# A change to a kernel

A Trainium2 kernel in raw Bass. Each change is traced through the code before it is run; then its result is given, and at the end why.

## The inputs

From the reference program:

~~~python
kernel_name = 'mk_adaln_ffn_d1_seqx_r4_637a3e'
_drawn_inputs = setup_inputs
def setup_inputs(seed: int=0):
    np.random.seed(seed)
    _w = jnp.asarray
    def _rec_inputs():
        import jax
        import jax.numpy as jnp
        _rk = jax.random.key(seed)
        x = -0.000125 + 0.9999 * jax.random.normal(jax.random.fold_in(_rk, 1), (32, 64, 256), jnp.float32)
        _lenS = 64 - jax.random.randint(jax.random.fold_in(_rk, 7), (32,), 0, max(1, 64 // 4) + 1, jnp.int32)
        _lenS2 = 64 - jax.random.randint(jax.random.fold_in(_rk, 8), (32,), 0, max(1, 64 // 4) + 1, jnp.int32)
        cond_1024 = jax.random.uniform(jax.random.fold_in(_rk, 11), (32, 256), jnp.float32, 0.0, 0.999927)
        return (x, cond_1024)
    x, cond_1024 = _rec_inputs()
    def _L0_cond_setup():
        import jax, jax.numpy as jnp
        import numpy as np
        DT = 0.001
        key = jax.random.key(seed)
        k1, k2 = jax.random.split(key)
        inputs = jax.random.normal(k1, (16, 512, 256), dtype=jnp.float32)
        initial_state = jax.random.uniform(k2, (16, 256), dtype=jnp.float32)
        return {'inputs': inputs, 'initial_state': initial_state}
    _L0_cond_all = _L0_cond_setup()
    _L0_cond_in = {k: v for k, v in _L0_cond_all.items() if k in ()}
    del _L0_cond_all
    def _L0_ffn_setup():
        import jax, jax.numpy as jnp
        import numpy as np
        HID, FFN, E, K = (256, 1024, 8, 2)
        CAP_FACTOR = 1.25
        key = jax.random.key(seed)
        k1, k2, k3, k4 = jax.random.split(key, 4)
        B, T = (4, 512)
        x = jax.random.normal(k1, (B, T, HID), dtype=jnp.float32)
        router_w = jax.random.normal(k2, (E, HID), dtype=jnp.float32) * 0.02
        w1 = jax.random.normal(k3, (E, HID, FFN), dtype=jnp.float32) * 0.02
        w2 = jax.random.normal(k4, (E, FFN, HID), dtype=jnp.float32) * 0.02
        return {'x': x, 'router_w': router_w, 'w1': w1, 'w2': w2}
    _L0_ffn_all = _L0_ffn_setup()
    _L0_ffn_in = {k: v for k, v in _L0_ffn_all.items() if k in ('router_w', 'w1', 'w2')}
    del _L0_ffn_all
    return {'x': x, 'cond_1024': cond_1024, 'L0_ffn_router_w': _L0_ffn_in['router_w'], 'L0_ffn_w1': _L0_ffn_in['w1'], 'L0_ffn_w2': _L0_ffn_in['w2']}
def setup_inputs(seed=0):
    import zlib
    import numpy as np
    out = dict(_drawn_inputs(seed))
    spreads = {}
    factors = {}
    for name, (base, spread) in spreads.items():
        noise = np.random.default_rng([zlib.crc32(name.encode()), seed]).standard_normal(out[name].shape)
        drawn = base * np.exp(spread * noise) if base else spread * noise
        out[name] = jnp.asarray(drawn.astype(out[name].dtype))
    for name, factor in factors.items():
        out[name] = (out[name] * factor).astype(out[name].dtype)
    return out
~~~

## The kernel

This version passes the check below. Parts that the changes do not touch are left out, as marked.

~~~python
from contextlib import ExitStack
import concourse.bass as bass
import numpy as np
from concourse import mybir
F32 = mybir.dt.float32
F32R = mybir.dt.float32r
BF16 = mybir.dt.bfloat16
I32 = mybir.dt.int32
U32 = mybir.dt.uint32
ALU = mybir.AluOpType
ACT = mybir.ActivationFunctionType
AX_X = mybir.AxisListType.X
P = 128
DT = np.float32(0.001)
SPIKE = float(np.float32(1.0) / DT)
TOP_K = 2
CAP_FACTOR = 1.25
HALF_ULP = 2.0 ** -25
RUN_MAX = 0.49
FAR = 4096.0
def adaln_ffn_kernel(nc, x, cond, router_w, w1, w2, out):
    B, T, H = x.shape
    E, _, FFN = w1.shape
    N = B * T
    TILES = N // P
    BPT = P // T
    KC = H // P
    FC = FFN // P
    CH = FC // 2
    CAP = max(1, int(CAP_FACTOR * N / E * TOP_K))
    ST = 2
    SLOTS = ST * P
    PAIRS = P
    HALF = PAIRS // 2
    EVENTS = P
    JM = 8
    D = E // 2
    MI = 3
    LIST = 2 * JM
    FINE = 2.0 ** -17
    X_MAX = RUN_MAX / (T * float(DT)) - 0.05
    WARM_START = 8
    WARM = (4, 4, 4, 6)
    WARM_MID = (3, 6, 3, 3, 2, 3)
    XG = TILES // 2
    SIGN_GROUPS = (1, 3, 5, 6)
    PLAIN_GROUPS = tuple(g for g in range(XG) if g not in SIGN_GROUPS)
    GW = 2 * H
    x_tiles = x.rearrange("(j h) t c -> (h t) j c", h=BPT)
    out_tiles = out.rearrange("(j h) t c -> (h t) j c", h=BPT)
    out_rows = out.rearrange("b t c -> (b t) c")
    x_in_rows = x.rearrange("b t c -> (b t) c")
    w1_rows = w1.rearrange("e h f -> (e h) f")
    with ExitStack() as ctx:
        def sb(name, shape, dt=F32):
            return ctx.enter_context(nc.sbuf_tensor(name, shape, dt))
        def psum(name, shape, dt=F32):
            return ctx.enter_context(nc.psum_tensor(name, shape, dt))
        def sem(name):
            return ctx.enter_context(nc.semaphore(name))
        cum_seq = sb("cum_seq", [P, P])
        cum_tile = sb("cum_tile", [P, P], BF16)
        zone = sb("zone", [P, P + B - 2], BF16)
        zone_half = sb("zone_half", [P, P + B - 2], BF16)
        tri = sb("tri", [2 * B, 2, 2, B])
        head_row = sb("head_row", [1, P], BF16)
        slot_neg = sb("slot_neg", [P, ST])
        channel_row = sb("channel_row", [1, H], BF16)
        fine_row = sb("fine_row", [1, H], BF16)
        middle_row = sb("middle_row", [1, H], BF16)
        list_no = sb("list_no", [2 * B, LIST])
        above = sb("above", [P, 1])
        ones_b = sb("ones_b", [P, P], BF16)
        odd_from = sb("odd_from", [P, 2 * E], BF16)
        ident = sb("ident", [P, P])
        ident_b = sb("ident_b", [P, P], BF16)
        none_b = sb("none_b", [P, E], BF16)
        ident3 = sb("ident3", [3 * B, B], BF16)
        slot1 = sb("slot1", [P, SLOTS], BF16)
        slot_no = sb("slot_no", [P, ST])
        first_two = sb("first_two", [P, TOP_K * E])
        desc = sb("desc", [P, E])
        cond3 = sb("cond3", [3 * B, H])
        theta = sb("theta", [3 * B, H])
        theta_r = sb("theta_r", [3 * B, H])
        theta_mid = sb("theta_mid", [3 * B, H], BF16)
        theta3 = sb("theta3", [3 * B, H], BF16)
        in_range = sb("in_range", [3 * B, H])
        spread = sb("spread", [3 * B, B, T], BF16)
        router_rows = sb("router_rows", [E, H])
        routerT = sb("routerT", [P, KC, E])
        router_s = sb("router_s", [P, KC, E])
        router_r = sb("router_r", [P, KC, E])
        router3 = sb("router3", [P, 3, KC, E], BF16)
        x_sb = sb("x_sb", [P, TILES, H])
        RING = 4
        rate = sb("rate", [P, RING, 2, H])
        spare_sb = sb("spare_sb", [P, TILES, H])
        zero1 = sb("zero1", [P, 1])
        floors = sb("floors", [P, RING, 2, H], BF16)
        cum_r = sb("cum_r", [P, P], F32R)
        x_hi = sb("x_hi", [P, RING, 2, H], F32R)
        x_lo = sb("x_lo", [P, RING, 2, H], F32R)
# ... lines 104 to 150 left out
        PI = 4
# ... lines 152 to 154 left out
        spare_theta = spare_sb[:, :, :].rearrange("p j c -> p (j c)")
        ev_pair = sb("ev_pair", [P, D, PAIRS])
        map_got = sb("map_got", [P, D, MI])
        pair_map = sb("pair_map", [P, ST, E, HALF], BF16)
        w1_index = sb("w1_index", [P, D], I32)
        w1_got = sb("w1_got", [P, D, FFN])
        w2_sb = sb("w2_sb", [P, E, FC, H])
        hT = spare_theta[:, 0:2 * FC * PAIRS].rearrange(
            "p (d f n) -> p d f n", d=2, f=FC)
        y = rate[:, 0, :, :]
        y_hi = sb("y_hi", [PAIRS, 2, H], F32R)
        y_lo = sb("y_lo", [PAIRS, 2, H], F32R)
        pairs = sb("pairs", [PAIRS, D, PI])
        pair_a = sb("pair_a", [PAIRS, D])
        pair_gate = sb("pair_gate", [PAIRS, D])
        to_out = sb("to_out", [PAIRS, D, SLOTS], F32R)
        ffn_out = floors[:, 0:2, :, :].rearrange("p a b c -> p (a b c)").bitcast(F32).rearrange(
            "p (t c) -> p t c", t=ST)
# ... lines 173 to 175 left out
        NV = 1 + 1 + 2 + 2 * ST * E + ST * TOP_K
# ... lines 177 to 202 left out
        GQ = 4
        NQ = TILES // GQ
        V = 28
# ... lines 206 to 210 left out
        g_w2 = w2_flat[:, size:2 * size].rearrange("p (s f c) -> p s f c", s=2, f=FC)
        g_h = w1_got[:, :, :].rearrange("p d f -> p (d f)").rearrange("p (f n) -> p f n", f=FC)
        g_acc = x_sb
        bank = [psum(f"bank{i}", [P, 512]) for i in range(8)]
# ... lines 215 to 232 left out
        zone_set = sem("zone_set")
        x_seen = sem("x_seen")
        cums = sem("cums")
        floored = sem("floored")
        signed = sem("signed")
        weighed = sem("weighed")
        events_set = sem("events_set")
        window_set = sem("window_set")
        positions_set = sem("positions_set")
        levels_set = sem("levels_set")
        offsets = sem("offsets")
        counts_set = sem("counts_set")
        more_set = sem("more_set")
        lists_set = sem("lists_set")
        fetched = sem("fetched")
        fetched_more = sem("fetched_more")
        level_rows = sem("level_rows")
        spiked = sem("spiked")
        spiked2 = sem("spiked2")
        level_set = sem("level_set")
        apart_set = sem("apart_set")
        turned_s = sem("turned_s")
        spikesT_out = sem("spikesT_out")
        spikesT_out2 = sem("spikesT_out2")
        info_set = sem("info_set")
        lead_set = sem("lead_set")
        lead_mats = sem("lead_mats")
        lead_ones_set = sem("lead_ones_set")
        lead_counts = sem("lead_counts")
        far_set = sem("far_set")
        far_in = sem("far_in")
        inactive_set = sem("inactive_set")
        limit_set = sem("limit_set")
        logits = sem("logits")
        shift_set = sem("shift_set")
        exps = sem("exps")
        chose = sem("chose")
        ranked = sem("ranked")
        routes = sem("routes")
        placed = sem("placed")
        placed2 = sem("placed2")
        channels_set = sem("channels_set")
        pairs_set = sem("pairs_set")
        maps_set = sem("maps_set")
        info_set2 = sem("info_set2")
        mapped = sem("mapped")
        map_out = sem("map_out")
        combined = sem("combined")
        out_set = sem("out_set")
        rows_clear = sem("rows_clear")
        index_set = sem("index_set")
        rows_in = sem("rows_in")
        y_ready = sem("y_ready")
        pairs_mapped = sem("pairs_mapped")
        few_in = sem("few_in")
        indexed = sem("indexed")
        pair_mm = sem("pair_mm")
        paired = sem("paired")
        w1_in = [sem(f"w1_in{i}") for i in range(D)]
        h_ready = sem("h_ready")
        h_done = sem("h_done")
        y_set = sem("y_set")
        y_hi_set = sem("y_hi_set")
        y_lo_set = sem("y_lo_set")
        added = sem("added")
        summed_up = sem("summed_up")
        verdict_mm = sem("verdict_mm")
        verdict_set = sem("verdict_set")
        warm_set = sem("warm_set")
        warmed = sem("warmed")
        turned = sem("turned")
        turned_out = sem("turned_out")
        gx_in = sem("gx_in")
        g_vec = sem("g_vec")
        g_rates = sem("g_rates")
        g_cums = sem("g_cums")
        g_xts = sem("g_xts")
        g_logits = sem("g_logits")
        g_max = sem("g_max")
        g_exps = sem("g_exps")
        g_hot = sem("g_hot")
        g_ranks = sem("g_ranks")
        g_routed = sem("g_routed")
        w_in = [sem("w_in0"), sem("w_in1")]
        h_mm = sem("h_mm")
        h_act = sem("h_act")
        y_mm = sem("y_mm")
        y_add = sem("y_add")
        out_done = sem("out_done")
        CUM = [bank[i] for i in (0, 1, 2, 6)]
        q4_ps = bank[3][:, 0:H]
        q_ps = bank[3][0:B, 0:H]
        q_act_ps = bank[3][B:2 * B, 0:H]
        offset_ps = bank[4][0:2 * B, 0:1]
        end_ps = bank[4][0:2 * B, 1:2]
        list_ps = bank[5][:, 64:64 + ST * (2 * LIST + 1)].rearrange("p (t i) -> p t i", t=ST)
        more_ps = bank[7][:, 32:32 + ST * 2 * LIST].rearrange("p (t q i) -> p t q i", t=ST, q=2)
        levels_ps = [bank[k][:, 0:H] for k in (0, 3)]
        turned_ps = [bank[k][:, 0:KC * P].rearrange("p (k s) -> p k s", k=KC) for k in (1, 6)]
        lead_ps = bank[3][:, 0:ST]
        logit_s = bank[7][:, 0:ST * E].rearrange("p (t e) -> p t e", t=ST)
        rank_ps_s = bank[5][:, 0:ST * 2 * E].rearrange("p (t e) -> p t e", t=ST)
        pair_place_ps = bank[4][:, 128:128 + ST * E].rearrange("p (t e) -> p t e", t=ST)
        event_place_ps = bank[5][:, 160:160 + ST * E].rearrange("p (t e) -> p t e", t=ST)
        pair_ps = bank[0][:, 32:32 + PI * D].rearrange("p (d i) -> p d i", d=D)
        verdict_ps = bank[6][0:1, 0:1]
        MAP = [bank[i][:, 0:MI] for i in (0, 1, 6, 7)]
        OUT = [bank[t][:, 0:H] for t in range(ST)]
        HID = [[bank[2], bank[3]], [bank[4], bank[5]]]
        Y = [bank[6][:, 0:H], bank[7][:, 0:H]]
        csum = bank[0][:, 0:KC * P].rearrange("p (k n) -> p k n", k=KC)
        logit = bank[1][:, 0:E]
        rank_ps = bank[2][:, 0:TOP_K * E]
        total_ps = bank[3][:, 0:TOP_K * E]
        def wait_floors(engine, g):
            if g in SIGN_GROUPS:
                engine.wait_ge(signed, SIGN_GROUPS.index(g) + 1)
            else:
                engine.wait_ge(floored, PLAIN_GROUPS.index(g) + 1)
        block = ctx.enter_context(nc.Block())
# ... lines 353 to 383 left out
        def _(pool):
# ... lines 385 to 403 left out
            def numbers(out, pattern, base=0, step=0):
                return g.iota(out, pattern, base=base, channel_multiplier=step,
                              allow_small_or_imprecise_dtypes=True)
            numbers(channel_row[:, :], [[1, H]]).then_inc(consts, 1)
            g.memset(above[:, :], 2.0 ** -60).then_inc(masks, 1)
# ... lines 409 to 458 left out
            def gather(d):
                pool.wait_ge(cleared, d + 1)
                pool.wait_ge(indexed, d + 1)
                g.indirect_dma_start(
                    out=w1_got[:, d, :], out_offset=None, in_=w1_rows[:, :],
                    in_offset=bass.IndirectOffsetOnAxis(ap=w1_index[:, d:d + 1], axis=0),
                    bounds_check=E * H - 1, oob_is_err=False, compute_op=ALU.bypass).then_inc(w1_in[d], 16)
# ... lines 466 to 483 left out
        MASKS = 26
        @block.tensor
        def _(pe):
            def keep_warm(n):
                for _ in range(n):
                    nc.tensor.matmul(bank[2][:, 0:4 * P], ones_b[:, :],
                                     ones_b[:, :].unsqueeze(1).to_broadcast([P, 4, P]), start=True, stop=True)
            def cumulate(g):
                if g >= len(CUM):
                    wait_floors(pe, g - len(CUM))
                pe.wait_ge(cum_r_set, 1)
                pe.wait_ge(rates, g + 1)
                nc.tensor.matmul(CUM[g % 4][:, 0:GW], cum_r[:, :], x_hi[:, g % RING, :, :].rearrange("p j c -> p (j c)"),
                                 start=True, stop=False)
                pe.wait_ge(rests, g + 1)
                nc.tensor.matmul(CUM[g % 4][:, 0:GW], cum_r[:, :], x_lo[:, g % RING, :, :].rearrange("p j c -> p (j c)"),
# ... lines 500 to 507 left out
            def weigh(g):
                wait_floors(pe, g)
                part = zone_half if g in SIGN_GROUPS else zone
                for i in range(2):
                    at = B - 2 - BPT * (2 * g + i)
                    mm = nc.tensor.matmul(q4_ps, part[:, at:at + P], floors[:, g % RING, i, :],
                                          start=False, stop=(g == XG - 1 and i == 1))
                mm.then_inc(weighed, 1)
            pe.wait_ge(ones_set, 1)
# ... lines 517 to 523 left out
            for g in range(XG):
                cumulate(g)
                if g == 0:
                    pe.wait_ge(masks, 8)
                    pe.wait_ge(zone_set, 2 * BPT + 1)
                    nc.tensor.matmul(q4_ps, head_row[:, :], fine_row[:, :], start=True, stop=False)
                    nc.tensor.matmul(q4_ps, ones_b[0:1, :], middle_row[:, :], start=False, stop=False)
                if g:
# ... lines 532 to 535 left out
            pe.wait_ge(events_set, 1)
            for i, at in enumerate((offset_ps, end_ps)):
                nc.tensor.matmul(at, tri[B:2 * B, i, :, :], events[B:2 * B, :], start=True, stop=True).then_inc(offsets, 1)
            keep_warm(WARM_MID[1])
            pe.wait_ge(positions_set, 1)
            pe.wait_ge(lists_set, 1)
            for t in range(ST):
                mm = nc.tensor.matmul(list_ps[:, t, :], batch_of[:, t * P:(t + 1) * P], lists[:, :], start=True, stop=True)
            mm.then_inc(fetched, 1)
            pe.wait_ge(levels_set, 1)
            for t in range(ST):
                nc.tensor.matmul(levels_ps[t], batch_of[B:2 * B, t * P:(t + 1) * P], levels[B:2 * B, :],
                                 start=True, stop=True).then_inc(level_rows, 1)
            pe.wait_ge(more_set, 2)
            for t in range(ST):
                mm = nc.tensor.matmul(more_ps[:, t, :, :], batch_of[0:B, t * P:(t + 1) * P], more_lists[:, :], start=True, stop=True)
            mm.then_inc(fetched_more, 1)
            keep_warm(WARM_MID[2])
            for t in range(ST):
                pe.wait_ge((spiked, spiked2)[t], 1)
                for k in range(KC):
                    mm = nc.tensor.matmul(turned_ps[t][:, k, :], spikes[:, t, k * P:(k + 1) * P], ident_b[:, :], start=True, stop=True)
                mm.then_inc(turned_s, 1)
            pe.wait_ge(info_set, 1)
            nc.tensor.matmul(lead_ps[:, 0:1], cum_tile[:, :], info[:, 0, 1:2], start=True, stop=True)
            nc.tensor.matmul(lead_ps[:, 1:2], cum_tile[:, :], info[:, 1, 1:2], start=True, stop=False)
            nc.tensor.matmul(lead_ps[:, 1:2], ones_b[:, :], info[:, 0, 1:2], start=False, stop=True).then_inc(lead_counts, 1)
            pe.wait_ge(router3_set, 1)
            for t in range(ST):
                pe.wait_ge((spikesT_out, spikesT_out2)[t], 1)
                for i, k in ((i, k) for i in range(3) for k in range(KC)):
                    mm = nc.tensor.matmul(logit_s[:, t, :], spikesT[:, k, t * P:(t + 1) * P], router3[:, i, k, :],
                                          start=(i == 0 and k == 0), stop=(i == 2 and k == KC - 1))
            mm.then_inc(logits, 1)
            keep_warm(WARM_MID[3])
            pe.wait_ge(lead_mats, ST)
            pe.wait_ge(lead_ones_set, 1)
            pe.wait_ge(chose, 1)
            for t in range(ST):
                mm = nc.tensor.matmul(rank_ps_s[:, t, :], lead_cum[:, t, :], chosen[:, t, :], start=True, stop=(t == 0))
                if t:
                    mm = nc.tensor.matmul(rank_ps_s[:, t, :], lead_ones[:, :], chosen[:, 0, :], start=False, stop=True)
            mm.then_inc(ranked, 1)
            keep_warm(WARM_MID[4])
            pe.wait_ge(routes, 1)
            for t in range(ST):
                nc.tensor.matmul(event_place_ps[:, t, :], cum_tile[:, :], routed[:, t, :], start=True, stop=False)
                for u in range(ST):
                    nc.tensor.matmul(event_place_ps[:, t, 1:E:2], ones_b[:, :], routed[:, u, 0:E:2],
                                     start=False, stop=False, skip_group_check=True)
                mm = nc.tensor.matmul(event_place_ps[:, t, :], ones_b[:, :], routed[:, 0, :] if t else none_b[:, :],
                                      start=False, stop=True)
            mm.then_inc(placed, 1)
            for t in range(ST):
                nc.tensor.matmul(pair_place_ps[:, t, :], ones_b[:, :], odd_from[:, 0:E], start=True, stop=False)
                if t:
                    nc.tensor.matmul(pair_place_ps[:, t, :], lead_ones[:, :], routed[:, 0, :], start=False, stop=False)
                mm = nc.tensor.matmul(pair_place_ps[:, t, :], lead_cum[:, t, :], routed[:, t, :], start=False, stop=True)
            mm.then_inc(placed2, 1)
            keep_warm(WARM_MID[5])
            def make_map(d):
                n = 0
                if d == 0:
                    pe.wait_ge(channels_set, 1)
                    pe.wait_ge(pairs_set, 1)
                for e in (2 * d, 2 * d + 1):
                    pe.wait_ge(maps_set, e + 1)
                    for t in range(ST):
                        mm = nc.tensor.matmul(MAP[d], ev_lane[:, t, e, :], ev_info[:, t, e, :],
                                              start=(n == 0), stop=(n == 2 * ST - 1))
                        n += 1
                mm.then_inc(mapped, 1)
            def take_pairs():
                pe.wait_ge(info_set2, 1)
                pe.wait_ge(pairs_mapped, E)
                for d in range(D):
                    for side in range(2):
                        at = slice(side * HALF, (side + 1) * HALF)
                        for t in range(ST):
                            mm = nc.tensor.matmul(pair_ps[at, d, :], pair_map[:, t, 2 * d + side, :], pair_info[:, t, :, 2 * d + side],
                                                  start=(t == 0), stop=(t == ST - 1))
                mm.then_inc(pair_mm, 1)
            def hidden(d):
                pe.wait_ge(w1_in[d], 16)
                pe.wait_ge(map_out, d + 1)
                for half in range(2):
                    if d >= 2:
                        pe.wait_ge(h_done, 2 * (d - 2) + half + 1)
                    for i in range(CH):
                        f = half * CH + i
                        mm = nc.tensor.matmul(HID[d % 2][half][:, i * PAIRS:(i + 1) * PAIRS],
                                              w1_got[:, d, f * P:(f + 1) * P], ev_pair[:, d, :], start=True, stop=True)
                    mm.then_inc(h_ready, 1)
            def project(d):
                pe.wait_ge(map_out, D)
                if d >= 2:
                    pe.wait_ge(y_set, d - 1)
                for f in range(FC):
                    if f % CH == 0:
                        pe.wait_ge(h_done, 2 * d + f // CH + 1)
                    for side in range(2):
                        if f == 0:
                            pe.wait_ge(w2_in[2 * d + side], 16)
                        at = slice(side * HALF, (side + 1) * HALF)
                        mm = nc.tensor.matmul(Y[d % 2][at, :], hT[:, d % 2, f, at], w2_sb[:, 2 * d + side, f, :],
                                              start=(f == 0), stop=(f == FC - 1))
                mm.then_inc(y_ready, 1)
            def combine(d):
                pe.wait_ge(paired, d + 1)
                if d == D - 1:
                    pe.wait_ge(y_set, d + 1)
                    for t in range(ST):
                        nc.tensor.matmul(OUT[t], to_out[:, d, t * P:(t + 1) * P].bitcast(F32), y[:, d % 2, :],
                                         start=False, stop=True).then_inc(combined, 1)
                else:
                    pe.wait_ge(y_hi_set, d + 1)
                    pe.wait_ge(y_lo_set, d + 1)
                    for t in range(ST):
                        nc.tensor.matmul(OUT[t], to_out[:, d, t * P:(t + 1) * P], y_hi[:, d % 2, :], start=(d == 0), stop=False)
                        nc.tensor.matmul(OUT[t], to_out[:, d, t * P:(t + 1) * P], y_lo[:, d % 2, :],
                                         start=False, stop=False).then_inc(combined, 1)
            for d in range(D):
                make_map(d)
                keep_warm(WARM[d])
            hidden(0)
            project(0)
            take_pairs()
            hidden(1)
            hidden(2)
            project(1)
            combine(0)
            hidden(3)
            project(2)
            combine(1)
            project(3)
            combine(2)
            combine(3)
            pe.wait_ge(summed_up, 1)
            nc.tensor.matmul(verdict_ps, fine_sum[:, :], carry_f[:, :], start=True, stop=True).then_inc(verdict_mm, 1)
            pe.wait_ge(verdict_set, 1)
            with pe.If(pe.value_load(verdict[0:1, 0:1]) != P * NV):
                pe.wait_ge(added, 16 * ST)
                pe.sem_inc(y_mm, 1)
                for k in range(KC):
                    mm = nc.tensor.transpose(bank[0][:, k * B:(k + 1) * B], cond3[0:B, k * P:(k + 1) * P], ident[0:B, 0:B])
                mm.then_inc(turned, 1)
                pe.wait_ge(turned_out, 1)
                with pe.Fori(0, TILES) as j:
                    pe.wait_ge(g_rates, j + 2)
                    for k in range(KC):
                        mm = nc.tensor.matmul(csum[:, k, :], g_rate[:, k * P:(k + 1) * P], cum_seq[:, :], start=True, stop=True)
                    mm.then_inc(g_cums, 1)
                    pe.wait_ge(g_xts, j + 1)
                    for k in range(KC):
                        mm = nc.tensor.matmul(logit, g_xt[:, k, :], routerT[:, k, :], start=(k == 0), stop=(k == KC - 1))
                    mm.then_inc(g_logits, 1)
                    pe.wait_ge(g_hot, j + 1)
                    nc.tensor.matmul(rank_ps, cum_tile[:, :], g_oh[:, :], start=True, stop=True)
                    nc.tensor.matmul(total_ps, ones_b[:, :], g_oh[:, :], start=True, stop=True).then_inc(g_ranks, 1)
                pe.wait_ge(g_routed, 1)
                with pe.Fori(0, E // 2) as pair:
                    for side in range(2):
                        with pe.Fori(0, NQ) as q:
                            step = (pair * 2 + side) * NQ + q
                            pe.wait_ge(w_in[side], pair * 32 + 32)
                            for f in range(FC):
                                if f < 2:
                                    pe.wait_ge(h_act, step * FC + 1)
                                else:
                                    pe.wait_ge(h_act, step * FC + f)
                                for k in range(KC):
                                    mm = nc.tensor.matmul(bank[f % 2][:, 0:GQ * P], g_w1[:, side, k, f * P:(f + 1) * P],
                                                          g_XT[:, k, bass.ds(q * (GQ * P), GQ * P)],
                                                          start=(k == 0), stop=(k == KC - 1))
                                mm.then_inc(h_mm, 1)
                            pe.wait_ge(h_act, step * FC + FC + 1)
                            pe.wait_ge(y_add, step * GQ + 1)
                            for s in range(GQ):
                                for f in range(FC):
                                    mm = nc.tensor.matmul(bank[2 + s][:, 0:H], g_h[:, f, s * P:(s + 1) * P], g_w2[:, side, f, :],
                                                          start=(f == 0), stop=(f == FC - 1))
                            mm.then_inc(y_mm, 1)
        @block.scalar
        def _(act):
            for i in range(1, 3):
                act.dma_start(cond3[i * B:(i + 1) * B, :], cond).then_inc(small_in, 16)
            act.dma_start(router_rows[:, :], router_w).then_inc(few_in, 16)
            def clear_got(d):
                nc.scalar.copy(w1_got[:, d, :], zero1[:, 0:1].to_broadcast([P, FFN])).then_inc(cleared, 1)
            act.wait_ge(warm_set, 2)
            clear_got(0)
            act.wait_ge(masks, 5)
            nc.scalar.copy(cum_r[:, :], cum_seq[:, :]).then_inc(cum_r_set, 1)
            def take_rates(g):
                act.wait_ge(x_in[g], 16)
                if g >= RING:
                    act.wait_ge(cums, g - RING + 1)
                nc.scalar.activation(x_hi[:, g % RING, :, :].rearrange("p j c -> p (j c)"),
                                     x_sb[:, 2 * g:2 * g + 2, :].rearrange("p j c -> p (j c)"), ACT.Relu).then_inc(rates, 1)
            def sign_floors(g):
                act.wait_ge(cums, g + 1)
                if g >= RING:
                    act.wait_ge(weighed, g - RING + 1)
                nc.scalar.activation(floors[:, g % RING, :, :].rearrange("p j c -> p (j c)"), CUM[g % 4][:, 0:GW],
                                     ACT.Sign, bias=above[:, 0:1]).then_inc(signed, 1)
            take_rates(0)
            take_rates(1)
            act.wait_ge(theta_rest, 1)
            nc.scalar.copy(theta3[B:2 * B, :], theta_r[B:2 * B, :]).then_inc(theta_set, 1)
            act.wait_ge(masks, 6)
            take_rates(2)
            take_rates(3)
            sign_floors(1)
            take_rates(4)
            take_rates(5)
            sign_floors(3)
            take_rates(6)
            take_rates(7)
            sign_floors(5)
            sign_floors(6)
            nc.scalar.activation(warm[:, 1:2], warm[:, 0:1], ACT.Exp).then_inc(warmed, 1)
            act.wait_ge(weighed, XG)
            nc.scalar.activation(signs[B:2 * B, :], q_act_ps, ACT.Sign,
                                 accum_out=events[B:2 * B, 0:1]).then_inc(events_set, 1)
            nc.scalar.activation(levels[B:2 * B, :], q_act_ps, ACT.Copy, bias=1.0).then_inc(levels_set, 1)
            act.wait_ge(masks, MASKS)
            act.wait_ge(window_set, 1)
            nc.scalar.activation(lists[B:2 * B, LIST:2 * LIST], list_no[B:2 * B, :], ACT.Identity,
                                 bias=offset[B:2 * B, :]).then_inc(positions_set, 1)
            clear_got(1)
            def gelu(d):
                if d >= 2:
                    act.wait_ge(y_ready, d - 1)
                for half in range(2):
                    act.wait_ge(h_ready, 2 * d + half + 1)
                    nc.scalar.activation(hT[:, d % 2, half * CH:(half + 1) * CH, :].rearrange("p f n -> p (f n)"),
                                         HID[d % 2][half][:, 0:CH * PAIRS], ACT.Gelu, scale=SPIKE).then_inc(h_done, 1)
            act.wait_ge(level_rows, ST)
            act.wait_ge(level_set, 1)
            nc.scalar.activation(apart[:, :], levels_ps[1], ACT.Square, scale=-1.0, bias=level[:, 1:2]).then_inc(apart_set, 1)
            act.wait_ge(apart_set, 1)
            nc.scalar.activation(spikes[:, 1, :], apart[:, :], ACT.Relu, scale=-1.0, bias=1.0).then_inc(spiked2, 1)
            act.wait_ge(lead_set, 1)
            nc.scalar.activation(lead_ones[:, :], ones_b[:, :], ACT.Copy, scale=lead[:, 0:1]).then_inc(lead_ones_set, 1)
            act.wait_ge(turned_s, ST)
            nc.scalar.copy(spikesT[:, :, P:2 * P], turned_ps[1]).then_inc(spikesT_out2, 1)
            act.wait_ge(inactive_set, 2)
            for t in range(ST):
                nc.scalar.activation(limit[:, t, :], first_two[:, :], ACT.Identity, scale=inactive[:, t:t + 1],
                                     bias=room_left[:, t:t + 1]).then_inc(limit_set, 1)
            clear_got(2)
            clear_got(3)
            act.wait_ge(shift_set, 1)
            nc.scalar.activation(expo[:, :, :], shifted[:, :, :], ACT.Exp).then_inc(exps, 1)
            act.wait_ge(warmed, 1)
            nc.scalar.activation(warm[:, 2:3], warm[:, 0:1], ACT.Gelu).then_inc(warmed, 1)
            def round_y(d):
                act.wait_ge(y_set, d + 1)
                if d >= 2:
                    act.wait_ge(combined, ST * (d - 1))
                nc.scalar.copy(y_hi[:, d % 2, :], y[:, d % 2, :]).then_inc(y_hi_set, 1)
            def check_x():
                for g in range(XG):
                    act.wait_ge(x_in[g], 16)
                nc.scalar.activation(x_over[:, :, :].rearrange("p j c -> p (j c)"), x_sb[:, :, :].rearrange("p j c -> p (j c)"),
                                     ACT.Relu, bias=x_bound[:, 0:1], accum_out=faults[:, 0:1]).then_inc(x_seen, 1)
            for d in range(D):
                gelu(d)
                if d >= 1:
                    round_y(d - 1)
                if d == 2:
                    check_x()
            act.wait_ge(verdict_set, 1)
            with act.If(act.value_load(verdict[0:1, 0:1]) != P * NV):
                act.wait_ge(added, 16 * ST)
                act.sem_inc(h_act, 1)
                with act.Fori(0, TILES) as j:
                    act.wait_ge(g_max, j + 1)
                    nc.scalar.activation(g_e[:, :], logit, ACT.Exp, bias=g_one[:, 1:2]).then_inc(g_exps, 1)
                with act.Fori(0, E * NQ) as step:
                    for f in range(FC):
                        act.wait_ge(h_mm, step * FC + f + 1)
                        if f == 0:
                            act.wait_ge(y_mm, step + 1)
                        nc.scalar.activation(g_h[:, f, :], bank[f % 2][:, 0:GQ * P], ACT.Gelu).then_inc(h_act, 1)
        @block.vector
        def _(dve):
            v = nc.vector
            steps = [0]
            def link(ins):
                steps[0] += 1
                ins.then_inc(vec, 1)
                dve.wait_ge(vec, steps[0])
            def loose(ins):
                steps[0] += 1
                ins.then_inc(vec, 1)
            v.memset(warm[:, 0:1], 0.0).then_inc(warm_set, 1)
            v.memset(zero1[:, :], 0.0).then_inc(warm_set, 1)
            loose(v.memset(carry_f[:, :], 1.0))
            loose(v.memset(zone[:, :], 0.0))
            loose(v.memset(zone_half[:, :], 0.0))
            loose(v.memset(head_row[:, :], 0.0))
            dve.wait_ge(vec, steps[0])
            for row, col in ((0, B - 2), (T, B - 1)):
                v.memset(zone[row:row + T, col:col + B + 1:B], 1.0).then_inc(zone_set, 1)
                v.memset(zone_half[row:row + T, col:col + B + 1:B], 0.5).then_inc(zone_set, 1)
            v.memset(head_row[:, 0:B], 1.0).then_inc(zone_set, 1)
            loose(v.memset(none_b[:, :], 0.0))
            dve.wait_ge(masks, 3)
            loose(v.tensor_scalar(spread[:, :, :], ident3[:, :].unsqueeze(2).to_broadcast([3 * B, B, T]), SPIKE, None, ALU.mult))
            dve.wait_ge(small_in, 3 * 16)
            link(v.tensor_scalar(theta[:, :], cond3[:, :], -1.0, HALF_ULP, ALU.add, ALU.add))
            link(v.tensor_copy(theta3[:, :], theta[:, :]))
            steps[0] += 1
            v.tensor_tensor(theta_r[:, :], theta[:, :], theta3[:, :], ALU.subtract).then_inc(vec, 1)
            dve.wait_ge(vec, steps[0])
            v.tensor_copy(theta_mid[2 * B:, :], theta_r[2 * B:, :]).then_inc(theta_rest, 1)
            def take_rests(g):
                dve.wait_ge(rates, g + 1)
                if g >= RING:
                    dve.wait_ge(cums, g - RING + 1)
                v.scalar_tensor_tensor(x_lo[:, g % RING, :, :].rearrange("p j c -> p (j c)"),
                                       x_sb[:, 2 * g:2 * g + 2, :].rearrange("p j c -> p (j c)"), 0.0,
                                       x_hi[:, g % RING, :, :].rearrange("p j c -> p (j c)"),
                                       ALU.max, ALU.subtract).then_inc(rests, 1)
            def take_floors(g):
                dve.wait_ge(cums, g + 1)
                if g >= RING:
                    dve.wait_ge(weighed, g - RING + 1)
                v.tensor_scalar(floors[:, g % RING, :, :].rearrange("p j c -> p (j c)"), CUM[g % 4][:, 0:GW],
                                0.0, -0.5, ALU.is_ge, ALU.add).then_inc(floored, 1)
# ... lines 867 to 877 left out
            dve.wait_ge(router_out, 1)
            loose(v.tensor_scalar(router_s[:, :, :], routerT[:, :, :], SPIKE, None, ALU.mult))
            take_rests(5)
            dve.wait_ge(vec, steps[0])
# ... lines 882 to 915 left out
            link(v.tensor_tensor(picked_more[:, :, :, :], more_ps, own[:, :, :].unsqueeze(2).to_broadcast([P, ST, 2, LIST]), ALU.mult))
            with nc.allow_low_precision("one term of a row is not zero, and it has at most eight bits"):
                v.tensor_reduce(info[:, :, :], picked_more[:, :, :, :], AX_X, ALU.add).then_inc(info_set, 1)
            dve.wait_ge(info_set, 1)
# ... lines 920 to 948 left out
            def make_lanes(e):
                for t in range(ST):
                    ins = v.tensor_scalar(ev_lane[:, t, e, :], slot1[:, 0:EVENTS], event_at[:, t, e:e + 1], None, ALU.is_equal)
                ins.then_inc(maps_set, 1)
            def make_index(d):
                dve.wait_ge(mapped, d + 1)
                link(v.tensor_copy(map_got[:, d, :], MAP[d]))
                v.scalar_tensor_tensor(w1_index[:, d:d + 1], map_got[:, d, 0:1], 2 * d * H - 1 + FAR, map_got[:, d, 1:2],
                                       ALU.add, ALU.add).then_inc(indexed, 1)
            def pair_events(d):
                v.tensor_scalar(ev_pair[:, d, :], slot1[:, 0:PAIRS], map_got[:, d, 2:3], None, ALU.is_equal).then_inc(map_out, 1)
            def take_y(d):
                dve.wait_ge(y_ready, d + 1)
                if d >= 2:
                    dve.wait_ge(combined, ST * (d - 1))
                v.tensor_scalar(y[:, d % 2, :], Y[d % 2], pair_gate[:, d:d + 1], None, ALU.mult).then_inc(y_set, 1)
            def rest_y(d):
                dve.wait_ge(y_hi_set, d + 1)
                v.tensor_tensor(y_lo[:, d % 2, :], y[:, d % 2, :], y_hi[:, d % 2, :], ALU.subtract).then_inc(y_lo_set, 1)
# ... lines 968 to 995 left out
            link(v.tensor_tensor(gate2[:, :], expo[:, :, 1], top_inv[:, :], ALU.mult))
            for k, (dst, gate) in enumerate(((gates_a, gate1), (gates_b, gate2))):
                loose(v.tensor_tensor(dst[:, :, :], kept[:, :, k * E:(k + 1) * E],
                                      gate[:, :].unsqueeze(2).to_broadcast([P, ST, E]), ALU.mult))
# ... lines 1000 to 1020 left out
            C = 1
# ... lines 1022 to 1026 left out
            C += 2
            for first, room in ((0, HALF), (1, PAIRS)):
                loose(v.tensor_scalar(faults[:, C:C + ST * D].rearrange("p (t e) -> p t e", t=ST),
                                      places[:, :, first:E:2], -float(room), None, ALU.add))
# ... lines 1031 to 1056 left out
            with dve.If(dve.value_load(verdict[0:1, 0:1]) != P * NV):
# ... lines 1058 to 1062 left out
                def set_up(ins):
                    setup[0] += 1
                    ins.then_inc(turned_out, 1)
                    dve.wait_ge(turned_out, setup[0])
# ... lines 1067 to 1072 left out
                with dve.Fori(0, TILES) as j:
                    done = [0]
                    def link(ins):
                        done[0] += 1
                        ins.then_inc(g_vec, 1)
                        dve.wait_ge(g_vec, j * V + done[0])
# ... lines 1079 to 1093 left out
                    for k in range(KC):
                        link(v.tensor_tensor(spk[:, k * BPT:(k + 1) * BPT, 0], fl[:, k * BPT:(k + 1) * BPT, 0],
                                                     floor_stateT[:, k, bass.ds(j * BPT, BPT)], ALU.subtract))
                    v.tensor_scalar(g_xt[:, :, :], g_sp[:, :, :], SPIKE, None, ALU.mult).then_inc(g_xts, 1)
                    dve.wait_ge(g_xts, j + 1)
                    link(v.tensor_copy(g_XT[:, :, bass.ds(j * P, P)], g_xt[:, :, :]))
# ... lines 1100 to 1136 left out
_INS = ["x", "cond_1024", "L0_ffn_router_w", "L0_ffn_w1", "L0_ffn_w2"]
_OUTS = [((32, 64, 256), "float32")]
def kernel(**inputs):
# ... lines 1140 to 1145 left out
    for name in _INS:
        a = _np.ascontiguousarray(inputs[name])
        arrays[f"in_{name}_dram"] = a
        args.append(nc.dram_tensor(f"in_{name}_dram", a.shape, _mybir.dt.from_np(a.dtype), kind="ExternalInput").ap())
    for i, (shape, dtype) in enumerate(_OUTS):
        dt = _mybir.dt.from_np(_np.dtype(dtype))
        args.append(nc.dram_tensor(f"out_{i}_dram", shape, dt, kind="ExternalOutput").ap())
    adaln_ffn_kernel(nc, *args)
    r = _run(nc, [arrays], core_ids=[0])
    return r.results[0]["out_0_dram"]
~~~

## The check

Each version is built for the chip and then run in the instruction-level simulator with its race detector on. The run must end, and the outputs must be finite and agree with the reference within bounds. A version can fail by a data race, a semaphore race, a deadlock, NaN or inf, wrong values, a read of memory that it has not written, or a refusal by the build. The simulator fills memory that was never written with NaN and refuses most reads of bytes that still belong to an earlier tile.

## Change 1, to the kernel above

~~~diff
--- before.py
+++ after.py
@@ -41,6 +41,7 @@
     X_MAX = RUN_MAX / (T * float(DT)) - 0.05
     WARM_START = 8
     WARM = (4, 4, 4, 6)
+    FIRST_PARTS = (3, 5, 7)
     WARM_MID = (3, 6, 3, 3, 2, 3)
     XG = TILES // 2
     SIGN_GROUPS = (1, 3, 5, 6)
@@ -289,6 +290,8 @@
         pair_mm = sem("pair_mm")
         paired = sem("paired")
         w1_in = [sem(f"w1_in{i}") for i in range(D)]
+        h_first = sem("h_first")
+        h_first_done = sem("h_first_done")
         h_ready = sem("h_ready")
         h_done = sem("h_done")
         y_set = sem("y_set")
@@ -619,20 +622,27 @@
                 pe.wait_ge(w1_in[d], 16)
                 pe.wait_ge(map_out, d + 1)
                 for half in range(2):
-                    if d >= 2:
-                        pe.wait_ge(h_done, 2 * (d - 2) + half + 1)
+                    if d == 2:
+                        pe.wait_ge(h_first_done, len(FIRST_PARTS))
+                    elif d > 2:
+                        pe.wait_ge(h_done, 2 * (d - 3) + half + 1)
                     for i in range(CH):
                         f = half * CH + i
                         mm = nc.tensor.matmul(HID[d % 2][half][:, i * PAIRS:(i + 1) * PAIRS],
                                               w1_got[:, d, f * P:(f + 1) * P], ev_pair[:, d, :], start=True, stop=True)
-                    mm.then_inc(h_ready, 1)
+                        if d == 0 and f in FIRST_PARTS:
+                            mm.then_inc(h_first, 1)
+                    if d:
+                        mm.then_inc(h_ready, 1)
             def project(d):
                 pe.wait_ge(map_out, D)
                 if d >= 2:
                     pe.wait_ge(y_set, d - 1)
                 for f in range(FC):
-                    if f % CH == 0:
-                        pe.wait_ge(h_done, 2 * d + f // CH + 1)
+                    if d == 0:
+                        pe.wait_ge(h_first_done, sum(last < f for last in FIRST_PARTS) + 1)
+                    elif f % CH == 0:
+                        pe.wait_ge(h_done, 2 * (d - 1) + f // CH + 1)
                     for side in range(2):
                         if f == 0:
                             pe.wait_ge(w2_in[2 * d + side], 16)
@@ -763,11 +773,19 @@
             nc.scalar.activation(lists[B:2 * B, LIST:2 * LIST], list_no[B:2 * B, :], ACT.Identity,
                                  bias=offset[B:2 * B, :]).then_inc(positions_set, 1)
             clear_got(1)
+            def first_gelu():
+                at = 0
+                for n, last in enumerate(FIRST_PARTS):
+                    act.wait_ge(h_first, n + 1)
+                    nc.scalar.activation(hT[:, 0, at:last + 1, :].rearrange("p f n -> p (f n)"),
+                                         HID[0][at // CH][:, at % CH * PAIRS:(last % CH + 1) * PAIRS],
+                                         ACT.Gelu, scale=SPIKE).then_inc(h_first_done, 1)
+                    at = last + 1
             def gelu(d):
                 if d >= 2:
                     act.wait_ge(y_ready, d - 1)
                 for half in range(2):
-                    act.wait_ge(h_ready, 2 * d + half + 1)
+                    act.wait_ge(h_ready, 2 * (d - 1) + half + 1)
                     nc.scalar.activation(hT[:, d % 2, half * CH:(half + 1) * CH, :].rearrange("p f n -> p (f n)"),
                                          HID[d % 2][half][:, 0:CH * PAIRS], ACT.Gelu, scale=SPIKE).then_inc(h_done, 1)
             act.wait_ge(level_rows, ST)
@@ -799,10 +817,10 @@
                     act.wait_ge(x_in[g], 16)
                 nc.scalar.activation(x_over[:, :, :].rearrange("p j c -> p (j c)"), x_sb[:, :, :].rearrange("p j c -> p (j c)"),
                                      ACT.Relu, bias=x_bound[:, 0:1], accum_out=faults[:, 0:1]).then_inc(x_seen, 1)
-            for d in range(D):
+            first_gelu()
+            for d in range(1, D):
                 gelu(d)
-                if d >= 1:
-                    round_y(d - 1)
+                round_y(d - 1)
                 if d == 2:
                     check_x()
             act.wait_ge(verdict_set, 1)
~~~

### Trace

1. Hunks in diff order.
- `FIRST_PARTS = (3, 5, 7)`: a new constant of three part ends.
- `h_first`, `h_first_done`: two new semaphores.
- `hidden(d)`: the d==2 and d>2 waits change. For d==0 the increments move to `h_first` after f=3, 5, 7. `h_ready` is raised only for d≥1. The banks are `HID[0]` = banks 2, 3 and `HID[1]` = banks 4, 5.
- `project(d)`: d==0 waits on `h_first_done`, and d≥1 on `h_done` shifted by 2.
- `first_gelu`: three activations from `HID[0]` into `hT[:, 0]`. `gelu(d)` has its `h_ready` count shifted by 2.
- The scalar loop calls `first_gelu()` and then runs d=1..3 with `round_y(d - 1)` unconditional.

2. Sizes. FFN=1024 gives FC=8 and CH=4. PAIRS=128, D=4, E=8. Part f occupies 128 fp32 columns, which is 512 bytes, so four parts fill one 2 KiB bank. Bank 2 therefore holds f=0..3 and bank 3 holds f=4..7.

3. Are the slices of `first_gelu` right?
- n=0: at=0, last=3. It reads `HID[0][0][:, 0:512]` and writes `hT[:, 0, 0:4, :]`, 512 elements on each side.
- n=1: at=4, last=5. `at // CH`=1, start 4%4*128=0, end (5%4+1)*128=256. That is bank 3 columns 0:256 into `hT[:, 0, 4:6, :]`, 256 elements.
- n=2: at=6, last=7. Start 2*128=256, end 512, in bank 3, into `hT[:, 0, 6:8, :]`.

All eight parts are covered once, and the shapes match. ScalarE may read PSUM and write SBUF in fp32, so the operands are legal.

4. Are the `h_first` counts right? `if d == 0 and f in FIRST_PARTS: mm.then_inc(h_first, 1)` raises it to 1 after f=3, 2 after f=5 and 3 after f=7. ScalarE waits for 1, 2, 3. Each increment is attached to a matmul, and the Trainium skill's TensorE page says that matmuls complete in program order. So every part's data has landed before it is read.

5. Does `project(0)` wait for the right part? `sum(last < f for last in FIRST_PARTS) + 1` gives 1 for f=0..3, 2 for f=4 and 5 (3 is below f), and 3 for f=6 and 7. Those are exactly the activations that wrote the parts. The data of `hT` slot 0 is ordered before its use.

6. Are the shifted counts consistent? `hidden(1)` raises `h_ready` to 1 and 2, `hidden(2)` to 3 and 4, `hidden(3)` to 5 and 6. `gelu(1)` waits for 1 and 2, `gelu(2)` for 3 and 4, `gelu(3)` for 5 and 6. `h_done` follows the same numbers. `project(1)` waits for 2*0+0+1=1 and then 2. `project(3)` waits for 5 and then 6. These agree.

7. Is reuse of the `HID` banks still ordered? `hidden(2)` rewrites banks 2 and 3 after `pe.wait_ge(h_first_done, len(FIRST_PARTS))`, so all three reads have finished. `hidden(3)` rewrites banks 4 and 5 after `h_done` reaches 2*(3-3)+half+1 = 1 or 2, which are `gelu(1)`'s two reads. Closed.

8. Is reuse of `hT` slot 0 ordered? `gelu(2)` waits for `y_ready` ≥ 1, raised by the last matmul of `project(0)`. `gelu(3)` waits for 2, raised by `project(1)`. Closed.

9. Can the new waits form a cycle? The tensor queue runs `hidden(0)`, `project(0)`, `take_pairs`, `hidden(1)`, `hidden(2)`, `project(1)`, and so on. `first_gelu` needs only `h_first`, which `hidden(0)` raises without waiting for ScalarE's output. `hidden(1)` has no bank wait. `gelu(1)` follows, and `round_y(0)` needs `y_set` ≥ 1 from the vector side, which follows `project(0)`. `gelu(2)` needs `hidden(2)`, which needs only `h_first_done`=3. No cycle appears on the printed lines. Whether an omitted line waits on `h_done` or `h_ready` with the former totals cannot be read here.

10. Two engines in one bank: what happens while bank 2 is read? After f=3 the tensor queue writes f=4..7, all in bank 3, while ScalarE reads bank 2. These are separate banks, so the first activation is clear of those writes.

11. What happens while bank 3 is read by the second activation? The increment at f=5 brings `h_first` to 2, and `act.wait_ge(h_first, n + 1)` with n=1 then admits ScalarE to bank 3 columns 0:256. TensorE has no wait between f=5 and f=6. It goes on to f=6 and f=7, writing bank 3 columns 256:512. Both accesses span all 128 partitions, so every quadrant is shared. The columns are disjoint, but the Trainium skill's PSUM page says that guarding must be by bank and quadrant and that TensorE writing against ScalarE reading disjoint columns of a bank raises a collision.

12. Does any other line order f=6 and f=7 against that read? For d=0 neither branch `if d == 2` nor `elif d > 2` applies, so `hidden(0)` has no wait inside its loop. The read waits for count 2, not 3. `project(0)` waits on the activations, but only after f=7 has been issued. No line closes the pair. Before the change, the one increment for this bank came after f=7, so the bank was complete before it was read.

13. Can timing keep them apart? The second activation follows the first, whose 512 columns take about 186+0.833*512 ≈ 612 ns by the ScalarE page. Meanwhile four further matmuls run, with fp32 operands. Their exact duration is not given, so overlap on one schedule is not computed. In any case elapsed time is not an ordering; no semaphore makes f=7 precede the read.

14. The third activation waits for count 3, after the last write to bank 3. `project(0)` writes bank 6, `take_pairs` bank 0, and `hidden(1)` banks 4 and 5. None of these meets it.

15. Weighing. Counts, slices, `hT` ordering and bank reuse all hold. The single fault is the middle part (f=4, 5), read from bank 3 while f=6 and f=7 are written there unordered. Because the columns are disjoint, values could survive if only byte overlap counted, which is the remaining chance of a pass. The likely first report is a PSUM bank conflict between TensorE's f=6 or f=7 matmul and the second `first_gelu` activation.

Verdict before the run: it fails with a data race (chance of passing: 22 in 100).

### Result

The version failed with a data race.

~~~text
PsumBankConflict: PSUM bank conflict (core 0): Activation READ(bank3) and the earlier PE WRITE(bank3) both use PSUM bank 3, partitions 0-31, and nothing orders them: the earlier instruction is PE instruction #172 and engine Activation is only synchronized with PE instructions through #170.
Prior Instruction I-502 :  PE Matmult out=[dt.float32@bank3_set+384:[[512, 128], [1, 128]]] in=[dt.float32@ev_pair_set:[[512, 128], [1, 128]], dt.float32@w1_got_set+896:[[4096, 128], [1, 128]]] start_tensor_calc=True stop_tensor_calc=True tile_size=(128, 128) tile_position=(0, 0)  update:S[h_first]++1
Current Instruction I-1006 : ACT Activation wait:S[h_first]>=2 out=[dt.float32@spare_sb_set+512:[[4096, 128], [1, 256]]] in=[dt.float32@bank3_set:[[512, 128], [1, 256]], 0, 999.9999389648438, 0] func=ActivationFunctionType.Gelu  update:S[h_first_done]++1
~~~

## Trying a fix

Steps 11 and 12 found this fault. Activation I-1006, admitted by `h_first` >= 2, reads bank 3; PE #172, matmul I-502 at column 384, is f=7, while the wait covers only through #170, f=5. Here, admission of bank 3's parts after its last matmul would order the pair.

~~~diff
--- before.py
+++ after.py
@@ -631,5 +631,5 @@
                         mm = nc.tensor.matmul(HID[d % 2][half][:, i * PAIRS:(i + 1) * PAIRS],
                                               w1_got[:, d, f * P:(f + 1) * P], ev_pair[:, d, :], start=True, stop=True)
-                        if d == 0 and f in FIRST_PARTS:
+                        if d == 0 and i == CH - 1:
                             mm.then_inc(h_first, 1)
                     if d:
@@ -776,6 +776,6 @@
             def first_gelu():
                 at = 0
-                for n, last in enumerate(FIRST_PARTS):
-                    act.wait_ge(h_first, n + 1)
+                for last in FIRST_PARTS:
+                    act.wait_ge(h_first, at // CH + 1)
                     nc.scalar.activation(hT[:, 0, at:last + 1, :].rearrange("p f n -> p (f n)"),
                                          HID[0][at // CH][:, at % CH * PAIRS:(last % CH + 1) * PAIRS],
~~~

`h_first` now rises after f=3 and f=7. The three activations wait for 1, 2 and 2, so bank 3 is fully written before either read. `h_first_done` still reaches 3, so `project(0)` and `hidden(2)` keep their waits, and `project(0)` still takes f=4 and 5 before the last activation. No wait is added and no cycle appears. The remaining risk is a left-out line that uses the former totals of `h_ready` or `h_done`. Chance of passing: 91 in 100.

The patched version passed the check.

The run confirms that the patch cures the fault in the simulator: both of `first_gelu`'s reads of bank 3 now follow `hidden(0)`'s last write to it, by an order and not by timing (the patched version was not run on a chip). All three activations and the per-part waits of `project(0)` remain. What is given up is the overlap of the middle activation with the matmuls of f=6 and f=7. Admission after the bank's last matmul is one order that serves, not the only one: a wait of f=6 for the middle activation would also order the pair (not run). The left-out lines that the forecast calls a risk did not stop the run.

## Why change 1 failed

The deciding rule, in the message and on the Trainium skill's PSUM page, is that two engines are kept apart by bank and quadrant, not by address. That page measured a TensorE write against a ScalarE read colliding at disjoint columns too, with error 1004 and mostly wrong reads, so a chip would be harmed where they overlap in time (not run).

In the passing kernel the one `h_ready` increment for bank 3 came after f=7.

The trace in hindsight. Steps 11 and 12 decided it. Step 13 left the overlap in time open; the result shows that the check needs only the missing order, and says nothing on timing. Step 9 left open whether an omitted line waits on the old `h_done` or `h_ready` totals; the patched version passes with the same new counts, so no such line stops it in the simulator. Step 9 also said too much where `hidden(0)` waits for no output of ScalarE and `hidden(2)` needs only `h_first_done`: both also wait for `map_out` and, through `w1_in`, for `clear_got` copies. Those copies stand earlier in the scalar queue than `first_gelu`, so they close no cycle. Step 15's doubt, that only overlapping bytes might count, is settled against: the two accesses touch disjoint columns and were still reported.

To carry over. When a PSUM bank's completion increment is split so that another engine starts on part of the bank, check whether TensorE still writes that bank, in a quadrant that the other engine uses, after the earlier increment and with nothing to order the two. Disjoint columns do not separate the accesses; different banks or different quadrants do. The same holds for any two of TensorE, ScalarE and VectorE.
